# A change to a kernel

A Trainium2 kernel in raw Bass. Each change is traced through the code before it is run; then its result is given, and at the end why.

## The inputs

From the reference program:

~~~python
kernel_name = 'mk_sandwich_d1_jaxref_r4_c9ff54'
~~~

The reference program's inputs, by name, type and shape:

~~~text
L0_attn_x: float32 [8, 512, 256]
L0_attn_in_proj_w: float32 [512, 256]
L0_attn_conv_w: float32 [512, 4]
L0_attn_x_proj_w: float32 [33, 512]
L0_attn_dt_proj_w: float32 [512, 1]
L0_attn_dt_proj_b: float32 [512]
L0_attn_A_log: float32 [512, 16]
L0_attn_D: float32 [512]
L0_attn_out_proj_w: float32 [256, 512]
L0_attn_norm_w: float32 [256]
L0_attn_norm_b: float32 [256]
L0_ffn_gate_w: float32 [256, 8]
L0_ffn_sh_gate: float32 [256, 512]
L0_ffn_sh_up: float32 [256, 512]
L0_ffn_sh_down: float32 [512, 256]
L0_ffn_rt_gate: float32 [8, 256, 512]
L0_ffn_rt_up: float32 [8, 256, 512]
L0_ffn_rt_down: float32 [8, 512, 256]
~~~

## The kernel

This version passes the check below. Parts that the changes do not touch are left out, as marked.

~~~python
from contextlib import ExitStack
import numpy as np
import concourse.bass as bass
from concourse import mybir
from concourse.alu_op_type import AluOpType as ALU
F32 = mybir.dt.float32
BF16 = mybir.dt.bfloat16
I32 = mybir.dt.int32
U32 = mybir.dt.uint32
ACT = mybir.ActivationFunctionType
AX = mybir.AxisListType
P = 128
# ... lines 13 to 15 left out
def build(nc, x, winT, conv_w, xprojT, dt_w, dt_b, A_log, D, woutT, norm_w, norm_b,
          gate_w, sh_gate, sh_up, sh_down, rt_gate, rt_up, rt_down, out):
    NB, L, DIM = x.shape
    DIN = winT.shape[1]
    N = A_log.shape[1]
    TAPS = conv_w.shape[1]
    KC = DIM // P
    C = DIN // P
    J = L // P
    NT = NB * J
    TOK = NB * L
    E, _, FF = rt_gate.shape
    FC = FF // P
    SLOT_TILES = (TOK + E * (P - 1)) // P
    CL = C * L
    H = 2
# ... lines 32 to 39 stand in the diff
    SUM_LAG = 3
# ... lines 41 to 48 stand in the diff
    x1_d = nc.dram_tensor("x1_rows", (TOK, DIM), F32).ap()
    xn_d = nc.dram_tensor("xn_rows", (TOK, DIM), F32).ap()
    xnT_d = nc.dram_tensor("xn_columns", (NB, P, KC * L), F32).ap()
    xs_d = nc.dram_tensor("slot_in", (SLOT_TILES * P, DIM), F32).ap()
    y_d = nc.dram_tensor("slot_out", (SLOT_TILES * P, DIM), F32).ap()
    bc_d = nc.dram_tensor("bc_rows", (NB, 2 * N, L), F32).ap()
    ysh_d = nc.dram_tensor("shared_rows", (TOK, DIM), F32).ap()
    ctx = ExitStack()
    with ctx:
        def sb(name, shape, dt=F32, where=ctx):
            return where.enter_context(nc.sbuf_tensor(name, shape, dt))
        def sem(name):
            return ctx.enter_context(nc.semaphore(name))
        ps = [ctx.enter_context(nc.psum_tensor(f"bank{i}", [P, 512], F32)) for i in range(2)]
        psB, psF = ps
        psX = ctx.enter_context(nc.psum_tensor("psX", [P, C, L], F32))
        psY = ctx.enter_context(nc.psum_tensor("psY", [P, H, L], F32))
# ... lines 66 to 73 left out
        shg = sb("shg", [P, KC, FF])
        shu = sb("shu", [P, KC, FF])
        shd = sb("shd", [P, FC, DIM])
        A = ExitStack()
# ... lines 78 to 91 left out
        acc = sb("acc", [P, C, L], where=A)
        tmp = sb("tmp", [P, C, L], where=A)
# ... lines 94 to 102 left out
        xnTb = sb("xnTb", [P, KC, L], where=A)
        prow = [sb(f"prow{i}", [P, L], where=A) for i in range(2)]
# ... lines 105 to 111 left out
        sga = sb("sga", [P, FC, L], where=A)
# ... lines 113 to 119 left out
        M = ctx.enter_context(ExitStack())
# ... lines 121 to 130 left out
        ysh = sb("ysh", [P, NT, DIM], where=M)
# ... lines 132 to 134 left out
        MS = ExitStack()
        ctx.enter_context(MS)
        actS = [sb(f"actS{i}", [P, FC, L], where=MS) for i in range(2)]
        xg = [sb(f"xg{i}", [P, KC, L], where=MS) for i in range(2)]
# ... lines 139 to 190 left out
        b_bcast = sem("b_bcast")
        b_loaded = [sem(f"b_loaded{i}") for i in range(PN // CG)]
        c_loaded = [sem(f"c_loaded{i}") for i in range(2)]
        e_gate = sem("early_gate_ready")
        e_gate_kept = sem("early_gate_kept")
        e_silu = sem("early_silu")
        e_up = sem("early_up_ready")
        e_act = sem("early_act")
        e_down = sem("early_down_ready")
# ... lines 200 to 205 stand in the diff
        dve_bx = sem("dve_bx")
        scanned = sem("scanned")
# ... lines 208 to 224 left out
        proj_ready = sem("proj_ready")
        prow_kept = sem("prow_kept")
# ... lines 227 to 236 left out
        dt_ready = sem("dt_ready")
# ... lines 238 to 242 left out
        x1_half = sem("x1_half")
        xn_ready = sem("xn_ready")
        xnT_ready = sem("xnT_ready")
        xnT_copied = sem("xnT_copied")
# ... lines 247 to 251 left out
        sh_loaded = sem("shared_weights_loaded")
# ... lines 253 to 264 left out
        xg_loaded = [sem(f"xg_loaded{i}") for i in range(2)]
        s_up = sem("shared_up_ready")
# ... lines 267 to 293 left out
        yshb_v = ysh_d.rearrange("(b j p) c -> b p j c", p=P, j=J)
        ysht_v = ysh_d.rearrange("(t p) c -> p t c", p=P)
# ... lines 296 to 304 left out
        def _(sp):
# ... lines 306 to 319 left out
            for h in range(H):
                for r in range(2):
                    for o in range(2):
                        first = ((2 * h + (o if r == 0 else 1 - o)) * 2 + r) * HP
                        sp.dma_start(wout[o * HP:(o + 1) * HP, 2 * h + r], woutT[first:first + HP]).then_inc(consts, 16)
            for dst, src in ((shg, sh_gate), (shu, sh_up), (shd, sh_down)):
                sp.dma_start(dst[:], src.rearrange("(k p) n -> p k n", p=P)).then_inc(sh_loaded, 16)
# ... lines 327 to 331 left out
            def load_b(f, par, g):
# ... lines 333 to 339 stand in the diff
                g, slot = k % CS, k % 2
                if not (isinstance(f, int) and f == 0 and k < 2):
                    sp.wait_ge(weighted, Q * f + CG * (k - 1))
                src = rows(f)[:, N + CG * g:N + CG * (g + 1)]
                sp.dma_start(cbc[:, CG * slot:CG * (slot + 1)], src.broadcast_to([P, CG, L])).then_inc(c_loaded[slot], 16)
            def iteration(i, par, do_lead, do_front, do_scan, do_back):
                b, f = i - 1, i + 1
                if do_lead:
                    next_x(i + 2)
                if do_back:
                    if not (isinstance(b, int) and b == 0):
                        sp.wait_ge(xn_stored, 16 * b)
                        sp.wait_ge(xnT_ready, KC * b)
                    sp.dma_start(xr[:], pick(xb_v, b)).then_inc(xres_loaded, 16)
                if do_scan:
                    for k in range(1, 5):
                        load_c(i, k)
                if do_front:
                    sp.wait_ge(prow_kept, f + 1)
                    sp.dma_start(rows(f).rearrange("a r t -> (a r) t"), prow[1 - par][0:2 * N]).then_inc(rows_stored, 16)
                if do_scan:
                    load_c(i, 5)
                if do_front:
                    load_b(f, 1 - par, 0)
                if do_scan:
                    load_c(i, 6)
                    load_c(i, 7)
                if do_back:
                    sp.wait_ge(x1_half, 2 * (b + 1))
                    sp.dma_start(pick(x1b_v, b), ao[:]).then_inc(x1_stored, 16)
                if do_front:
                    load_b(f, 1 - par, 1)
# ... lines 372 to 378 stand in the diff
                if do_front:
                    load_c(f, 0)
                if do_back:
                    sp.wait_ge(xnT_copied, KC * (b + 1))
                    sp.dma_start(xnT_d[bass.ds(b, 1)].rearrange("a p c -> p (a c)"),
                                 xnTb[:].rearrange("p k t -> p (k t)")).then_inc(xnT_kept, 16)
            iteration(-1, 1, True, True, False, False)
            sp.wait_ge(zeroed, 1)
            sp.dma_start(xs_d.rearrange("(t p) c -> p t c", p=P),
                         ao[:, 0:1].broadcast_to([P, SLOT_TILES, DIM])).then_inc(slots_zeroed, 16)
            iteration(0, 0, True, True, True, False)
            iteration(1, 1, True, True, True, True)
            for i in range(2, NB - 2):
# ... lines 392 to 403 stand in the diff
                sp.dma_start(wg[:, e], rt_gate[e].rearrange("(k p) n -> p k n", p=P)).then_inc(rt_loaded, 16)
# ... lines 405 to 412 left out
            def load_residual(dst, h):
                for g in range(NB // 2):
# ... lines 415 to 422 stand in the diff
                    load_slots(s + i + 2, i)
# ... lines 424 to 428 left out
            def store_out(q, i, src, first):
                sp.wait_ge(f_ready, q + 1)
                sp.dma_start(outp_v[bass.ds(q, 1)].rearrange("a p h c -> p (a h) c"),
                             src[:, bass.ds(2 * (q - first), 2), :]).then_inc(f_stored[i], 16)
# ... lines 433 to 440 left out
        def _(pool):
# ... lines 442 to 446 left out
            def inject(i, par, q):
                h, n = divmod(q, N)
                k = i * Q + q
                if h == 0:
                    if n % (2 * CG) == 0:
                        pool.wait_ge(b_loaded[n // (2 * CG)], 16 * (i + 1))
                    if n == 0:
                        pool.wait_ge(xh_ready, i + 1)
                if not (isinstance(k, int) and k < RB):
                    pool.wait_ge(scanned, k - RB + 1)
                nc.gpsimd.tensor_tensor(bx[q % RB][:], xh[par][:, h * CH:(h + 1) * CH],
                                        bbc[:, n // 2].unsqueeze(1).broadcast_to([P, CH, L]),
                                        ALU.mult).then_inc(pool_bx, 1)
            def weigh(i, q):
# ... lines 461 to 467 left out
                nc.gpsimd.tensor_tensor(w[:], w[:], cbc[:, n % (2 * CG)].unsqueeze(1).broadcast_to([P, CH, L]),
                                        ALU.mult).then_inc(weighted, 1)
            def loss(f, par):
                pool.wait_ge(soft_ready, f + 1)
# ... lines 472 to 478 stand in the diff
                            inject(i + 1, 1 - par, q + RB - Q)
                    weigh(i, q)
                    if do_front and q == 20:
                        loss(i + 1, 1 - par)
            for q in range(0, RB, 2):
# ... lines 484 to 523 left out
        def _(act):
# ... lines 525 to 544 left out
            def lead(f, par, q):
# ... lines 546 to 548 left out
                if q == 30:
                    if not (isinstance(f, int) and f == 0):
                        act.wait_ge(dt_ready, C * f)
# ... lines 552 to 554 left out
            def front(f, par, q):
# ... lines 556 to 564 left out
                if q == 10:
                    act.wait_ge(conv_done, C * (f + 1))
                    if not (isinstance(f, int) and f < 2):
                        act.wait_ge(y_kept, H * (f - 1))
                    nc.scalar.activation(xh[par][:], acc[:], ACT.Silu).then_inc(xh_ready, 1)
                if q in (12, 13):
                    act.wait_ge(dtin_ready, f + 1)
                    act.wait_ge(xh_ready, f + 1)
                    for c in (0, 1) if q == 12 else (2, 3):
                        last = nc.scalar.activation(acc[:, c], psF[:], ACT.Identity,
                                                    scale=dtw[:, c:c + 1], bias=dtb[:, c:c + 1])
# ... lines 576 to 585 stand in the diff
                if q == 16:
                    act.wait_ge(u_ready, f + 1)
                    nc.scalar.activation(lt[:], tmp[:], ACT.Identity, bias=1.0).then_inc(sf, 1)
                if q == 17:
                    act.wait_ge(sf, 2 * f + 2)
                    nc.scalar.activation(lt[:], lt[:], ACT.Identity, bias=mone[:]).then_inc(lt_ready, 1)
# ... lines 592 to 594 left out
                if q == 22:
                    act.wait_ge(loss_ready, f + 1)
                    nc.scalar.activation(dt[par][:], tmp[:], ACT.Square, scale=HALF_ROOT).then_inc(sq_ready, 1)
                if q == 23:
                    nc.scalar.activation(acc[:], acc[:], ACT.Relu).then_inc(relu_ready, 1)
                if q in (25, 26, 27, 28):
                    c = q - 25
                    act.wait_ge(dt_summed, C * f + c + 1)
                    nc.scalar.activation(dt[par][:, c], psF[:], ACT.Identity).then_inc(dt_ready, 1)
            def back(b, q):
                if q == 5:
                    act.wait_ge(mv_ready[0], b + 1)
                    moments(0, b, mv[0])
                if q == 7:
                    act.wait_ge(xres_loaded, 16 * (b + 1))
                    if not (isinstance(b, int) and b == 0):
                        act.wait_ge(x1_stored, 16 * b)
                    else:
                        act.wait_ge(slots_zeroed, 16)
                    apply(0, ao, xr, range(J)).then_inc(h0_ready, 1)
                if q == 10:
                    act.wait_ge(y_kept, H * (b + 1))
                    nc.scalar.activation(yv[:], yv[:], ACT.Silu).then_inc(ys_ready, 1)
                if q == 20:
                    act.wait_ge(mv_ready[1], b + 1)
                    moments(1, b, mv[1])
                if q in (21, 23):
                    h = q // 2 - 10
                    if h == 0:
                        if not (isinstance(b, int) and b == 0):
                            act.wait_ge(logit_kept, b)
                    else:
                        act.wait_ge(x1_half, 2 * b + 1)
                    apply(1, x1_bank, ao, (2 * h, 2 * h + 1)).then_inc(x1_normed, 1)
                if q == 26:
                    act.wait_ge(mv_ready[2], b + 1)
                    moments(2, b, mv[2])
                    apply(2, xr, ao, (0, 1))
                if q == 27:
                    apply(2, xr, ao, (2, 3)).then_inc(xn_ready, 1)
                if q in (29, 30):
                    k = q - 29
                    if k == 0 and not (isinstance(b, int) and b == 0):
                        act.wait_ge(xnT_kept, 16 * b)
# ... lines 639 to 658 stand in the diff
                    act.wait_ge(oproj_ready, 2 * b)
                for r in range(2):
                    last = nc.scalar.activation(yv[:, 2 * h + r], psY[:, r], ACT.Identity)
                last.then_inc(y_kept, 1)
            def decays(i, par, q):
                h, n = divmod(q, N)
                if not (isinstance(i, int) and i == 0 and q < RD):
                    act.wait_ge(scanned, i * Q + q - RD + 1)
                if n == 0:
                    act.wait_ge(dt_ready, C * i + CH * (h + 1))
                for c in range(CH):
                    e = nc.scalar.activation(decay[q % RD][:, c, 1:L], dt[par][:, h * CH + c, 1:L], ACT.Exp,
                                             scale=aneg[:, h * CH + c, n:n + 1])
# ... lines 672 to 677 stand in the diff
                    elif do_front:
                        decays(i + 1, 1 - par, q + RD - Q)
                    if do_back and q == SUM_LAG - 1:
                        keep_y(i - 1, 1)
                    if do_scan and q == N + SUM_LAG - 1:
                        keep_y(i, 0)
                    if do_front:
# ... lines 685 to 692 stand in the diff
                        act.wait_ge(mv0_ready, i + 1)
                        nc.scalar.activation(mv[0][:].rearrange("p j a -> p (j a)"),
                                             mv0[par][:].rearrange("p j a -> p (j a)"),
                                             ACT.Identity).then_inc(mv_ready[0], 1)
                    if do_lead:
                        lead(i + 2, par, q)
            def first_front():
                A, B = slice(0, CH), slice(CH, C)
# ... lines 701 to 704 left out
                def silu(c):
                    act.wait_ge(conv_done, c + 1)
                    nc.scalar.activation(xh[0][:, c], acc[:, c], ACT.Silu).then_inc(
# ... lines 708 to 713 left out
                def absolute(h, part):
                    act.wait_ge(z_done if h else z_half, 1)
                    nc.scalar.activation(tmp[:, part], acc[:, part], ACT.Abs).then_inc(sf if h else abs_half, 1)
# ... lines 717 to 768 left out
                act.wait_ge(proj_ready, 1)
                nc.scalar.activation(prow[0][:], psF[:], ACT.Identity).then_inc(prow_kept, 1)
# ... lines 771 to 788 left out
                act.wait_ge(dt_ready, C)
                apply(3, h1, xin, range(J)).then_inc(h1_ready, 1)
            first_front()
            iteration(0, 0, True, True, True, False, False)
            iteration(1, 1, True, True, True, True, False)
# ... lines 794 to 807 stand in the diff
            nc.scalar.activation(score[:], mx[:], ACT.Sigmoid).then_inc(score_ready, 1)
            def sh_silu(g, c):
                u = g * FC + c
                act.wait_ge(s_up, u + 1)
                if not (isinstance(u, int) and u < 2):
                    act.wait_ge(s_act, u - 1)
                nc.scalar.activation(sg[c % 2][:], psX[:, c % 2], ACT.Silu).then_inc(s_silu, 1)
# ... lines 815 to 826 stand in the diff
            def rt_silu(s, i):
                act.wait_ge(r_up, s + 1)
                if not (isinstance(s, int) and s < 2):
                    act.wait_ge(r_act, s - 1)
                nc.scalar.activation(sg[i][:], psX[:, i], ACT.Silu).then_inc(r_silu, 1)
            def rt_out(s, i):
# ... lines 833 to 835 left out
                nc.scalar.activation(yo[i][:], (psF, psG)[i][:, 0:DIM], ACT.Identity).then_inc(yo_ready, 1)
                act.wait_ge(yo_ready, s + 1)
                act.dma_start(pick(yt_v, s), yo[i][:]).then_inc(yo_stored[i], 16)
            act.wait_ge(s_kept, 2 * LATE)
# ... lines 840 to 854 left out
            def fin(q, i):
                act.wait_ge(f_mv, q + 1)
                nc.scalar.activation(fln[i][:], fmv[i][:, :, 1], ACT.Ln, bias=epsc[:])
                nc.scalar.activation(fnm[i][:], fmv[i][:, :, 0], ACT.Identity, scale=-1.0).then_inc(f_rs, 1)
# ... lines 859 to 876 left out
        def _(dve):
# ... lines 878 to 924 left out
            def back(b, q):
                if q in (16, 18):
                    h = q // 2 - 8
                    dve.wait_ge(h0_ready, b + 1)
                    dve.wait_ge(oproj_ready, 2 * b + h + 1)
                    half = ao[:, 2 * h:2 * h + 2].rearrange("p a c -> p (a c)")
                    nc.vector.tensor_tensor(half, psF[:], half, ALU.add).then_inc(ao_done, 1)
                if q == 18:
                    dve.wait_ge(ao_done, 2 * b + 2)
                    stats(1, cb, b, ao, mv[1], mv_ready[1])
                if q in (22, 24):
                    h = q // 2 - 11
                    if h == 0:
                        dve.wait_ge(xres_loaded, 16 * (b + 1))
                    dve.wait_ge(x1_normed, 2 * b + h + 1)
                    rows = slice(2 * h, 2 * h + 2)
                    nc.vector.tensor_tensor(ao[:, rows].rearrange("p a c -> p (a c)"), psF[:],
                                            xr[:, rows].rearrange("p a c -> p (a c)"),
                                            ALU.add).then_inc(x1_half, 1)
# ... lines 944 to 949 stand in the diff
                nc.vector.tensor_tensor(sga[:, c], psB[:], sga[:, c], ALU.mult).then_inc(e_act, 1)
            def choose(b):
                dve.wait_ge(logit_ready, b + 1)
                nc.vector.tensor_copy(logits[:, bass.ds(b * J, J), :].rearrange("p j e -> p (j e)"),
# ... lines 954 to 968 stand in the diff
                nc.vector.tensor_tensor_scan(st[q % RS][:].rearrange("p c t -> p (c t)"),
# ... lines 970 to 983 stand in the diff
                        choose(i - 2)
                    if do_front:
                        front(i + 1, 1 - par, q)
                    if do_lead:
                        lead(i + 2, par, q)
            def first_front():
# ... lines 990 to 1017 left out
                nc.vector.tensor_scalar(aneg[:], alog[:], -1.0, None, ALU.mult).then_inc(setup, 1)
# ... lines 1019 to 1028 left out
                                                   op1=ALU.min).then_inc(min_done, 1)
            first_front()
# ... lines 1031 to 1038 stand in the diff
                back(NB - 1, q)
                if q == 20:
# ... lines 1041 to 1062 left out
            def sh_act(g, gp, c):
                u = g * FC + c
                dve.wait_ge(s_silu, u + 1)
                if c == 0 and not (isinstance(g, int) and g < 2):
                    dve.wait_ge(s_down, 2 * (g - 1))
                nc.vector.tensor_tensor(actS[gp][:, c], sg[c % 2][:], psX[:, 2 + c % 2], ALU.mult).then_inc(s_act, 1)
# ... lines 1069 to 1092 left out
            def scale_rows(b):
                dve.wait_ge(xrow_loaded[b], 16)
                dve.wait_ge(score_ready, 1)
                nc.vector.tensor_tensor(xrow[b], xrow[b],
                                        score[:, b * J:(b + 1) * J].unsqueeze(2).broadcast_to([P, J, DIM]),
# ... lines 1098 to 1106 stand in the diff
                    dve.wait_ge(r_up, s - 1)
                nc.vector.tensor_copy(xsT[i][:].rearrange("p k t -> p (k t)"), psB[:, 0:KC * P]).then_inc(xsT_copied, 1)
            def rt_act(s, i):
                dve.wait_ge(r_silu, s + 1)
                if not (isinstance(s, int) and s < 2):
                    dve.wait_ge(actT_ready, s - 1)
                nc.vector.tensor_tensor(actN[i][:], sg[i][:], psX[:, 2 + i], ALU.mult).then_inc(r_act, 1)
# ... lines 1114 to 1118 left out
            dve.wait_ge(s_down, 2 * LATE)
# ... lines 1120 to 1137 left out
            def fin_sum(q, i):
                dve.wait_ge(gathered[i], (32 // FRING) * (q - i) + 32)
                nc.vector.tensor_tensor(fy[i][:], fy[i][:], ysh[:, bass.ds(2 * q, 2), :], ALU.add).then_inc(f_chain, 1)
# ... lines 1141 to 1149 left out
            def fin_out(q, i, dst, first):
                dve.wait_ge(f_normed, q + 1)
                pair = dst[:, bass.ds(2 * (q - first), 2), :]
# ... lines 1153 to 1159 stand in the diff
            for q in range(NQ):
                if q == NQ // 2:
# ... lines 1162 to 1166 left out
        def _(pe):
            pe.wait_ge(ident_made, 2)
            def first_front():
# ... lines 1170 to 1192 left out
                last.then_inc(proj_ready, 1)
# ... lines 1194 to 1211 left out
            def front(f, par, q):
# ... lines 1213 to 1241 left out
                if q == 14:
# ... lines 1243 to 1246 left out
                    last.then_inc(proj_ready, 1)
                if q in (25, 26, 27, 28):
# ... lines 1249 to 1251 left out
                    if c:
                        pe.wait_ge(dt_ready, C * f + c)
                    else:
                        pe.wait_ge(prow_kept, f + 1)
                        if f >= 2:
                            pe.wait_ge(x1_half, 2 * (f - 1))
                    nc.tensor.matmul(psF[:], ident[:], acc[:, c], start=True, stop=False)
                    nc.tensor.matmul(psF[:], ident[:], tmp[:, c], start=False, stop=False)
                    nc.tensor.matmul(psF[:], minus[:], lt[:, c], start=False, stop=True).then_inc(dt_summed, 1)
            def back(b, q, do_front):
                if q in (15, 17):
                    h = q // 2 - 7
                    pe.wait_ge(ys_ready, b + 1)
                    if h == 1:
# ... lines 1266 to 1272 stand in the diff
                            last = nc.tensor.matmul(psF[:, (j % 2) * DIM:(j % 2 + 1) * DIM],
                                                    yv[:, c, j * P:(j + 1) * P], wout[:, c],
                                                    start=(c == 0), stop=(c == C - 1))
                    last.then_inc(oproj_ready, 1)
                if q in (29, 30):
                    k = q - 29
                    pe.wait_ge(xn_ready, b + 1)
                    if k == 1:
# ... lines 1281 to 1286 stand in the diff
                        last = nc.tensor.transpose(psF[:, j * P:(j + 1) * P], xr[:, j, k * P:(k + 1) * P], ident[:])
                    last.then_inc(xnT_ready, 1)
            def choose(b):
                pe.wait_ge(xnT_copied, KC * (b + 1))
                if b < NB - 1:
                    pe.wait_ge(ao_done, 2 * (b + 2))
                for j in range(J):
                    for k in range(KC):
                        last = nc.tensor.matmul(psF[:, j * E:(j + 1) * E], xnTb[:, k, j * P:(j + 1) * P],
                                                gw[:, k], start=(k == 0), stop=(k == KC - 1))
                last.then_inc(logit_ready, 1)
            def spread_b(i, par, q):
                n = q % N
# ... lines 1300 to 1306 stand in the diff
                if q in (1, 3, 5, 7, 13, 15, 17, 19):
                    gate = q < 10
                    c = q // 2 if gate else (q - 13) // 2
                    if q == 1:
                        pe.wait_ge(sh_loaded, 16 * 3)
                        pe.wait_ge(xnT_copied, KC * (e + 1))
                        if e:
                            pe.wait_ge(e_kept, J * e)
                    w = shg if gate else shu
                    for k in range(KC):
                        last = nc.tensor.matmul(psB[:], w[:, k, c * P:(c + 1) * P], xnTb[:, k],
                                                start=(k == 0), stop=(k == KC - 1))
                    last.then_inc(e_gate if gate else e_up, 1)
                if q in (21, 23, 25, 27):
                    j = (q - 21) // 2
                    pe.wait_ge(e_act, FC * (e + 1))
                    for c in range(FC):
                        last = nc.tensor.matmul(psB[:, 0:DIM], sga[:, c, j * P:(j + 1) * P], shd[:, c],
                                                start=(c == 0), stop=(c == FC - 1))
                    last.then_inc(e_down, 1)
            def early_taken(e, q):
                if q in (1, 3, 5, 7):
                    pe.wait_ge(e_gate_kept, FC * e + q // 2 + 1)
                if q in (13, 15, 17, 19):
# ... lines 1331 to 1336 stand in the diff
                        half = slice(r * HP, (r + 1) * HP)
                        o = r if c == 0 else 1 - r
                        done = nc.tensor.matmul(psY[o * HP:(o + 1) * HP, r], weights(half, c), src[half, c],
                                                start=first, stop=last_)
                return done
            def total(i, par, q):
                h, n = divmod(q, N)
                pe.wait_ge(weighted, i * Q + q + 1)
                if n == 0 and not (isinstance(i, int) and i == 0 and h == 0):
                    pe.wait_ge(y_kept, H * i + h)
                if n == 0:
                    tiles(xh[par][:, h * CH:(h + 1) * CH], lambda half, c: dD[half, h * CH + c], True, False)
# ... lines 1349 to 1374 stand in the diff
            first_front()
            iteration(0, 0, True, True, False)
            iteration(1, 1, True, True, True)
            for i in range(2, NB - 2):
                iteration(i, i % 2, True, True, True)
# ... lines 1380 to 1388 left out
            def sh_up_(g, c, i):
                u = g * FC + c
                if c == 0:
                    pe.wait_ge(xg_loaded[i], 8 * (g - i) + 16)
                if not (isinstance(u, int) and u < 2):
                    pe.wait_ge(s_act, u - 1)
                for w, bank in ((shg, psX[:, c % 2]), (shu, psX[:, 2 + c % 2])):
                    for k in range(KC):
                        last = nc.tensor.matmul(bank, w[:, k, c * P:(c + 1) * P], xg[i][:, k],
                                                start=(k == 0), stop=(k == KC - 1))
                last.then_inc(s_up, 1)
            pe.wait_ge(y_kept, H * NB)
# ... lines 1401 to 1406 left out
            def sh_down_(g, gp):
                pe.wait_ge(s_act, (g + 1) * FC)
                for j in range(J):
                    if j % 2 == 0 and not (isinstance(g, int) and g == 0):
                        pe.wait_ge(s_kept, 2 * g + j // 2 - 1)
                    for c in range(FC):
                        last = nc.tensor.matmul((psF, psG)[j // 2][:, (j % 2) * DIM:(j % 2 + 1) * DIM],
                                                actS[gp][:, c, j * P:(j + 1) * P], shd[:, c],
# ... lines 1415 to 1424 stand in the diff
                    pe.wait_ge(xsT_copied, s)
# ... lines 1426 to 1514 left out
~~~

## The check

Each version is built for the chip and then run in the instruction-level simulator with its race detector on. The run must end, and the outputs must be finite and agree with the reference within bounds. A version can fail by a data race, a semaphore race, a deadlock, NaN or inf, wrong values, a read of memory that it has not written, or a refusal by the build. The simulator fills memory that was never written with NaN and refuses most reads of bytes that still belong to an earlier tile.

## Change 1, to the kernel above

~~~diff
--- before.py
+++ after.py
@@ -32,8 +32,11 @@
     CH = C // H
     Q = H * N
     PN = N // 2
-    PQ = H * PN
+    BY_POOL = [q % 2 == 0 and q not in (30,) for q in range(Q)]
+    PQ = sum(BY_POOL)
     DQ = Q - PQ
+    NTH_P = [sum(BY_POOL[:q]) for q in range(Q + 1)]
+    NTH_D = [q - sum(BY_POOL[:q]) for q in range(Q + 1)]
     RD = 2
     RB = 4
     RS = 8
@@ -41,8 +44,9 @@
     EARLY_AT = (1, 3, 5, 7, 13, 15, 17, 19, 21, 23, 25, 27)
     CG = 4
     CS = N // CG
-    LATE = 2
-    EARLY = NB - LATE
+    LAST = NB - 3
+    LATE_B = (NB - 4, NB - 2, NB - 1)
+    LATE = len(LATE_B)
     HP = P // 2
     FRING = 8
     G3 = 2 * N
@@ -200,6 +204,14 @@
         e_kept = sem("early_kept")
         e_stored = sem("early_stored")
         ysh_loaded = sem("ysh_loaded")
+        l_gate = sem("last_gate_ready")
+        l_gate_kept = sem("last_gate_kept")
+        l_silu = sem("last_silu")
+        l_up = sem("last_up_ready")
+        l_act = sem("last_act")
+        l_down = sem("last_down_ready")
+        l_kept = sem("last_kept")
+        l_stored = sem("last_stored")
         rows_stored = sem("rows_stored")
         decay_ready = sem("decay_ready")
         pool_bx = sem("pool_bx")
@@ -333,7 +345,7 @@
                 if g == 0:
                     sp.wait_ge(rows_stored, 16 * (f + 1))
                 if not (isinstance(f, int) and f == 0):
-                    sp.wait_ge(pool_bx, PQ * (f - 1) + PN + CG * (g + 1))
+                    sp.wait_ge(pool_bx, PQ * (f - 1) + NTH_P[N + 2 * CG * (g + 1)])
                 src = rows(f)[:, 0:N].rearrange("a (m two) t -> a two m t", two=2)[:, 0, CG * g:CG * (g + 1)]
                 sp.dma_start(bbc[:, CG * g:CG * (g + 1)], src.broadcast_to([P, CG, L])).then_inc(b_loaded[g], 16)
             def load_c(f, k):
@@ -372,7 +384,7 @@
                 if do_back:
                     sp.wait_ge(xn_ready, b + 1)
                     sp.dma_start(pick(xnb_v, b), xr[:]).then_inc(xn_stored, 16)
-                if do_scan and not (isinstance(i, int) and i < 2):
+                if do_scan and 2 <= i <= NB - 3:
                     e = i - 2
                     sp.wait_ge(e_kept, J * (e + 1))
                     sp.dma_start(pick(yshb_v, e), ystage[:]).then_inc(e_stored, 16)
@@ -392,12 +404,15 @@
                 iteration(i, i % 2, True, True, True, True)
             iteration(NB - 2, 0, False, True, True, True)
             iteration(NB - 1, 1, False, False, True, True)
+            sp.wait_ge(l_kept, 2)
+            sp.dma_start(yshb_v[LAST],
+                         tmp[:, 0:2].rearrange("p h (a d) -> p (h a) d", d=DIM)).then_inc(l_stored, 16)
             iteration(NB, 0, False, False, False, True)
             sp.wait_ge(xnT_kept, 16 * NB)
             sp.wait_ge(x1_stored, 16 * NB)
             sp.wait_ge(xn_stored, 16 * NB)
             sp.wait_ge(logit_kept, NB)
-            sp.dma_start(xg[1][:].rearrange("p k t -> p (k t)"), xnT_d[NB - 1]).then_inc(xg_loaded[1], 16)
+            sp.dma_start(xg[1][:].rearrange("p k t -> p (k t)"), xnT_d[LATE_B[1]]).then_inc(xg_loaded[1], 16)
             for b in range(NB):
                 sp.dma_start(xrow[b], xnb_v[b]).then_inc(xrow_loaded[b], 16)
             for e in range(E):
@@ -415,8 +430,10 @@
                     rows = slice((h * NB // 2 + g) * J, (h * NB // 2 + g + 1) * J)
                     sp.dma_start(dst[:, g * J:(g + 1) * J, :], x1t_v[:, rows, :]).then_inc(f_loaded[h], 16)
             load_residual(fx0, 0)
-            sp.wait_ge(e_stored, 16 * EARLY)
-            sp.dma_start(ysh[:, 0:EARLY * J, :], ysht_v[:, 0:EARLY * J, :]).then_inc(ysh_loaded, 16)
+            sp.wait_ge(e_stored, 16 * (NB - 4))
+            sp.dma_start(ysh[:, 0:LATE_B[0] * J, :], ysht_v[:, 0:LATE_B[0] * J, :]).then_inc(ysh_loaded, 16)
+            sp.wait_ge(l_stored, 16)
+            sp.dma_start(ysh[:, LAST * J:(LAST + 1) * J, :], yshb_v[LAST]).then_inc(ysh_loaded, 16)
             with sp.Fori(0, SLOT_TILES - 4, 2) as s:
                 for i in range(2):
                     sp.wait_ge(xsT_ready, s + i + 1)
@@ -472,7 +489,7 @@
                 nc.gpsimd.tensor_tensor(lt[:], lt[:], dt[par][:], ALU.subtract).then_inc(loss_ready, 1)
             def iteration(i, par, do_front):
                 for q in range(Q):
-                    if q % 2 == 0:
+                    if BY_POOL[(q + RB) % Q]:
                         if q + RB < Q:
                             inject(i, par, q + RB)
                         elif do_front:
@@ -576,10 +593,10 @@
                     if q == 13:
                         last.then_inc(z_done, 1)
                 if q == 14:
+                    act.wait_ge(proj_ready, f + 1)
+                    nc.scalar.activation(prow[par][:], psF[:], ACT.Identity).then_inc(prow_kept, 1)
                     act.wait_ge(z_done, f + 1)
                     nc.scalar.activation(tmp[:], acc[:], ACT.Abs).then_inc(sf, 1)
-                    act.wait_ge(proj_ready, f + 1)
-                    nc.scalar.activation(prow[par][:], psF[:], ACT.Identity).then_inc(prow_kept, 1)
                 if q == 15:
                     act.wait_ge(sf, 2 * f + 1)
                     nc.scalar.activation(tmp[:], tmp[:], ACT.Exp, scale=-1.0).then_inc(u_ready, 1)
@@ -639,20 +656,32 @@
                         act.wait_ge(logit_ready, b)
                     act.wait_ge(xnT_ready, KC * b + k + 1)
                     nc.scalar.activation(xnTb[:, k], psF[:], ACT.Identity).then_inc(xnT_copied, 1)
+            def early_silu(e):
+                act.wait_ge(e_gate_kept, FC * (e + 1))
+                nc.scalar.activation(sga[:], sga[:], ACT.Silu).then_inc(e_silu, 1)
             def early(e, q):
                 if q in (1, 3, 5, 7):
                     c = q // 2
                     act.wait_ge(e_gate, FC * e + c + 1)
                     nc.scalar.activation(sga[:, c], psB[:], ACT.Identity).then_inc(e_gate_kept, 1)
-                if q == 10:
-                    act.wait_ge(e_gate_kept, FC * (e + 1))
-                    nc.scalar.activation(sga[:], sga[:], ACT.Silu).then_inc(e_silu, 1)
                 if q in (21, 23, 25, 27):
                     j = (q - 21) // 2
                     act.wait_ge(e_down, J * e + j + 1)
                     if j == 0 and not (isinstance(e, int) and e == 0):
                         act.wait_ge(e_stored, 16 * e)
                     nc.scalar.activation(ystage[:, j], psB[:, 0:DIM], ACT.Identity).then_inc(e_kept, 1)
+            def last(q):
+                if q in (1, 2, 3, 4):
+                    c = q - 1
+                    act.wait_ge(l_gate, c + 1)
+                    nc.scalar.activation(acc[:, c], psF[:], ACT.Identity).then_inc(l_gate_kept, 1)
+                if q == 10:
+                    act.wait_ge(l_gate_kept, FC)
+                    nc.scalar.activation(acc[:], acc[:], ACT.Silu).then_inc(l_silu, 1)
+                if q in (26, 28):
+                    h = q // 2 - 13
+                    act.wait_ge(l_down, h + 1)
+                    nc.scalar.activation(tmp[:, h], psF[:], ACT.Identity).then_inc(l_kept, 1)
             def keep_y(b, h):
                 act.wait_ge(summed, b * Q + (h + 1) * N)
                 if h == 0 and not (isinstance(b, int) and b == 0):
@@ -672,6 +701,8 @@
                 e.then_inc(decay_ready, 1)
             def iteration(i, par, do_lead, do_front, do_scan, do_back, do_early=True):
                 for q in range(Q):
+                    if do_early:
+                        early(i - 2, q)
                     if q + RD < Q:
                         if do_scan:
                             decays(i, par, q + RD)
@@ -685,8 +716,10 @@
                         front(i + 1, 1 - par, q)
                     if do_back:
                         back(i - 1, q)
-                    if do_early:
-                        early(i - 2, q)
+                    if do_early and q == 10:
+                        early_silu(i - 2)
+                    if not do_front:
+                        last(q)
                     if q == 10 and (do_front or do_back):
                         ln_exp_tables()
                     if do_scan and q == 8:
@@ -794,14 +827,14 @@
             with act.Fori(2, NB - 3, 2) as i:
                 iteration(i, 0, True, True, True, True)
                 iteration(i + 1, 1, True, True, True, True)
-            iteration(NB - 2, 0, False, True, True, True)
-            iteration(NB - 1, 1, False, False, True, True)
+            iteration(NB - 2, 0, False, True, True, True, False)
+            iteration(NB - 1, 1, False, False, True, True, False)
             keep_y(NB - 1, 1)
             for q in range(11):
                 back(NB - 1, q)
             ln_exp_tables()
             act.wait_ge(xnT_kept, 16 * (NB - 1))
-            act.dma_start(xg[0][:].rearrange("p k t -> p (k t)"), xnT_d[NB - 2]).then_inc(xg_loaded[0], 16)
+            act.dma_start(xg[0][:].rearrange("p k t -> p (k t)"), xnT_d[LATE_B[0]]).then_inc(xg_loaded[0], 16)
             for q in range(11, Q):
                 back(NB - 1, q)
             act.wait_ge(mx_ready, 1)
@@ -815,12 +848,16 @@
             def sh_keep(g):
                 for h in range(2):
                     act.wait_ge(s_down, 2 * g + h + 1)
-                    first = (EARLY + g) * J + 2 * h
+                    first = LATE_B[g] * J + 2 * h
                     nc.scalar.activation(ysh[:, first:first + 2, :].rearrange("p a c -> p (a c)"),
                                          (psF, psG)[h][:], ACT.Identity).then_inc(s_kept, 1)
             for g in range(LATE):
                 for c in range(FC):
                     sh_silu(g, c)
+                if g + 2 < LATE:
+                    act.wait_ge(s_up, FC * (g + 1))
+                    act.dma_start(xg[g % 2][:].rearrange("p k t -> p (k t)"),
+                                  xnT_d[LATE_B[g + 2]]).then_inc(xg_loaded[g % 2], 16)
                 if g:
                     sh_keep(g - 1)
             sh_keep(LATE - 1)
@@ -944,6 +981,10 @@
                 if q == 25:
                     dve.wait_ge(x1_half, 2 * (b + 1))
                     stats(2, cb, b, ao, mv[2], mv_ready[2])
+            def last_act(c):
+                dve.wait_ge(l_silu, 1)
+                dve.wait_ge(l_up, c + 1)
+                nc.vector.tensor_tensor(acc[:, c], psF[:], acc[:, c], ALU.mult).then_inc(l_act, 1)
             def early_act(e, c):
                 dve.wait_ge(e_silu, e + 1)
                 dve.wait_ge(e_up, FC * e + c + 1)
@@ -954,15 +995,15 @@
                                       psF[:, 0:J * E]).then_inc(logit_kept, 1)
             def inject(i, par, q):
                 h, n = divmod(q, N)
-                dve.wait_ge(b_bcast, i * DQ + q // 2 + 1)
+                dve.wait_ge(b_bcast, i * DQ + NTH_D[q] + 1)
                 nc.vector.tensor_tensor(bx[q % RB][:], xh[par][:, h * CH:(h + 1) * CH],
                                         psB[:].unsqueeze(1).broadcast_to([P, CH, L]), ALU.mult).then_inc(dve_bx, 1)
             def scan(i, q):
                 k = i * Q + q
-                if q % 2 == 0:
-                    dve.wait_ge(pool_bx, i * PQ + q // 2 + 1)
+                if BY_POOL[q]:
+                    dve.wait_ge(pool_bx, i * PQ + NTH_P[q] + 1)
                 else:
-                    dve.wait_ge(dve_bx, i * DQ + q // 2 + 1)
+                    dve.wait_ge(dve_bx, i * DQ + NTH_D[q] + 1)
                 dve.wait_ge(decay_ready, k + 1)
                 if not (isinstance(k, int) and k < RS):
                     dve.wait_ge(summed, k - RS + 1)
@@ -970,14 +1011,16 @@
                                              decay[q % RD].rearrange("p c t -> p (c t)"),
                                              bx[q % RB][:].rearrange("p c t -> p (c t)"),
                                              0.0, ALU.mult, ALU.add).then_inc(scanned, 1)
-            def iteration(i, par, do_lead, do_front, do_scan, do_back, do_choose=True):
+            def iteration(i, par, do_lead, do_front, do_scan, do_back, do_choose=True, do_early=False):
                 for q in range(Q):
                     if do_scan:
                         scan(i, q)
-                        if q % 2 == 0:
+                        if q + 1 < Q and not BY_POOL[q + 1]:
                             inject(i, par, q + 1)
-                    if do_choose and q in (13, 15, 17, 19):
+                    if do_early and q in (13, 15, 17, 19):
                         early_act(i - 2, (q - 13) // 2)
+                    if do_scan and not do_front and q in (12, 13, 14, 15):
+                        last_act(q - 12)
                     if do_back:
                         back(i - 1, q)
                     if do_choose and q == 20:
@@ -1031,8 +1074,8 @@
             iteration(0, 0, True, True, True, False, False)
             iteration(1, 1, True, True, True, True, False)
             with dve.Fori(2, NB - 3, 2) as i:
-                iteration(i, 0, True, True, True, True)
-                iteration(i + 1, 1, True, True, True, True)
+                iteration(i, 0, True, True, True, True, True, True)
+                iteration(i + 1, 1, True, True, True, True, True, True)
             iteration(NB - 2, 0, False, True, True, True)
             iteration(NB - 1, 1, False, False, True, True)
             for q in range(Q):
@@ -1098,9 +1141,9 @@
                                         ALU.mult).then_inc(xrow_scaled, 1)
             scale_rows(0)
             for u in range(2, LATE * FC):
-                scale_rows(u - 1)
-                sh_act(u // FC, u // FC, u % FC)
-            scale_rows(NB - 1)
+                if u - 1 < NB:
+                    scale_rows(u - 1)
+                sh_act(u // FC, u // FC % 2, u % FC)
             def copy_xsT(s, i):
                 dve.wait_ge(xsT_ready, s + 1)
                 if not (isinstance(s, int) and s < 2):
@@ -1153,7 +1196,7 @@
                 nc.vector.tensor_tensor(pair, fy[i][:], pair, ALU.add).then_inc(f_ready, 1)
             NQ = NT // 2
             LAG = 2
-            dve.wait_ge(ysh_loaded, 16)
+            dve.wait_ge(ysh_loaded, 32)
             for q in range(LAG):
                 fin_sum(q, q)
             dve.wait_ge(f_loaded[0], 16 * (NB // 2))
@@ -1266,7 +1309,9 @@
                         pe.wait_ge(ao_done, 2 * b + 1)
                     elif do_front:
                         pe.wait_ge(prow_kept, b + 3)
-                    elif b > 0:
+                    elif b == NB - 2:
+                        pe.wait_ge(l_act, FC)
+                    else:
                         pe.wait_ge(xnT_copied, KC * b)
                     for j in (2 * h, 2 * h + 1):
                         for c in range(C):
@@ -1281,6 +1326,8 @@
                         pe.wait_ge(xnT_copied, KC * b + 1)
                     elif do_front:
                         pe.wait_ge(dt_ready, C * (b + 3))
+                    elif b == NB - 2:
+                        pe.wait_ge(l_kept, 2)
                     else:
                         pe.wait_ge(x1_half, 2 * b + 2)
                     for j in range(J):
@@ -1300,7 +1347,7 @@
                 if q == 1:
                     pe.wait_ge(prow_kept, i + 1)
                 if not (isinstance(i, int) and i == 0 and q == 1):
-                    pe.wait_ge(dve_bx, i * DQ + q // 2)
+                    pe.wait_ge(dve_bx, i * DQ + NTH_D[q])
                 nc.tensor.matmul(psB[:], ident[:, n:n + 1].broadcast_to([P, P]), prow[par][:],
                                  start=True, stop=True).then_inc(b_bcast, 1)
             def early(e, q):
@@ -1331,6 +1378,38 @@
                     pe.wait_ge(e_act, FC * e + (q - 13) // 2 + 1)
                 if q in (21, 23, 25, 27):
                     pe.wait_ge(e_kept, J * e + (q - 21) // 2 + 1)
+            def last(q):
+                if q in (0, 1, 2, 3, 11, 12, 13, 14):
+                    gate = q < 4
+                    c = q if gate else q - 11
+                    if q == 0:
+                        pe.wait_ge(sh_loaded, 16 * 3)
+                        pe.wait_ge(xnT_copied, KC * (LAST + 1))
+                        pe.wait_ge(dt_ready, C * NB)
+                    elif gate:
+                        pe.wait_ge(l_gate_kept, c)
+                    elif c == 0:
+                        pe.wait_ge(l_gate_kept, FC)
+                    else:
+                        pe.wait_ge(l_act, c)
+                    w = shg if gate else shu
+                    for k in range(KC):
+                        done = nc.tensor.matmul(psF[:], w[:, k, c * P:(c + 1) * P], xnTb[:, k],
+                                                start=(k == 0), stop=(k == KC - 1))
+                    done.then_inc(l_gate if gate else l_up, 1)
+                if q in (25, 27):
+                    h = q // 2 - 12
+                    pe.wait_ge(l_act, FC)
+                    if h == 0:
+                        pe.wait_ge(x1_half, 2 * (NB - 1))
+                    else:
+                        pe.wait_ge(l_kept, 1)
+                    for j in (2 * h, 2 * h + 1):
+                        for c in range(FC):
+                            done = nc.tensor.matmul(psF[:, (j % 2) * DIM:(j % 2 + 1) * DIM],
+                                                    acc[:, c, j * P:(j + 1) * P], shd[:, c],
+                                                    start=(c == 0), stop=(c == FC - 1))
+                    done.then_inc(l_down, 1)
             def tiles(src, weights, first, last_):
                 for c in range(CH):
                     for r in range(2):
@@ -1349,26 +1428,30 @@
                 tiles(st[q % RS], lambda half, c: ident[half, half], False, n == N - 1).then_inc(summed, 1)
             def iteration(i, par, do_front, do_scan, do_back):
                 for q in range(Q):
-                    if do_scan and i >= 2:
-                        if q in EARLY_AT:
-                            pe.wait_ge(dve_bx, i * DQ + q // 2 + 1)
-                            early(i - 2, q)
-                        if q - 1 in EARLY_AT:
-                            early_taken(i - 2, q - 1)
-                            spread_b(i, par, q + 1)
-                    if q % 2 == 1 and not (do_scan and i >= 2 and q in EARLY_AT):
+                    do_early = do_scan and 2 <= i <= NB - 3
+                    if do_early and q in EARLY_AT:
+                        pe.wait_ge(dve_bx, i * DQ + NTH_D[q + 1])
+                        early(i - 2, q)
+                    elif do_early and q - 1 in EARLY_AT:
+                        early_taken(i - 2, q - 1)
+                        spread_b(i, par, q + 1)
+                    elif not BY_POOL[(q + 2) % Q]:
                         if q + 2 < Q:
                             if do_scan:
                                 spread_b(i, par, q + 2)
                         elif do_front:
                             spread_b(i + 1, 1 - par, q + 2 - Q)
+                    if do_back and q in (15, 17):
+                        back(i - 1, q, do_front)
                     if do_scan and q >= SUM_LAG:
                         total(i, par, q - SUM_LAG)
                     elif do_back:
                         total(i - 1, 1 - par, q + Q - SUM_LAG)
                     if do_front:
                         front(i + 1, 1 - par, q)
-                    if do_back:
+                    else:
+                        last(q)
+                    if do_back and q not in (15, 17):
                         back(i - 1, q, do_front)
                     if q == 19 and i >= 2:
                         choose(i - 2)
@@ -1415,10 +1498,14 @@
                                                 start=(c == 0), stop=(c == FC - 1))
                     if j % 2:
                         last.then_inc(s_down, 1)
-            for u in range(2, LATE * FC):
+            for u in range(2, 2 * FC):
                 sh_up_(u // FC, u % FC, u // FC)
             sh_down_(0, 0)
-            sh_down_(1, 1)
+            for g in range(2, LATE):
+                for c in range(FC):
+                    sh_up_(g, c, g % 2)
+                sh_down_(g - 1, (g - 1) % 2)
+            sh_down_(LATE - 1, (LATE - 1) % 2)
             def xsT_(s, i):
                 pe.wait_ge(xsl_loaded[i], 8 * (s - i) + 16)
                 if not (isinstance(s, int) and s == 0):
~~~

### Trace

1. The diff, in order.
- Constants: `BY_POOL`, `PQ`, `DQ`, `NTH_P`, `NTH_D` move step q=30 from Pool to DVE. `LAST = NB - 3`, `LATE_B` and `LATE` = 3 replace `EARLY`.
- Eight semaphores `l_*` are added.
- SP: the wait in `load_b` changes, the range of early stores changes, tmp is stored to `yshb_v[LAST]`, and the sources of xg and the `ysh` loads change.
- Pool: the `inject` condition changes.
- ACT: the q=14 order is swapped. `early` moves to the head of the step, `early_silu` is split off, and `last` is new (acc, tmp, psF). `sh_keep` and the xg reload change.
- DVE: `last_act` is new, `inject` and `scan` counts use the tables, `early_act` gets its own flag, and `ysh_loaded` becomes 32.
- PE: waits in `back` and `spread_b` change, `last` is new (psF), the dispatch of `early`, `early_taken` and `spread_b` becomes one if/elif chain, `back` at q=15 and 17 moves ahead of `total`, and the late loop runs over three blocks.

2. Numbers. `load_c(i, k)` covers k = 0..7 in groups of CG=4, so Q=32, and with H=2, N=16. `BY_POOL` is true for even q except 30, so PQ=15 and DQ=17. The entries used below are NTH_D[29]=14, NTH_D[30]=15, NTH_D[31]=16, NTH_D[32]=17.

3. `load_b` waits `PQ * (f - 1) + NTH_P[N + 2 * CG * (g + 1)]`. For g=0 this is NTH_P[24]=12, and for g=1 NTH_P[32]=15. Pool's uses q=16..22 make the count 12 and q=24, 26, 28 make it 15. The counts cover the last bbc readers.

4. Pool trips. At q=26, `BY_POOL[30]` is false and nothing is emitted. At q=28, `BY_POOL[0]` is true and step 0 of i+1 is emitted. Pool therefore gives 15 increments per iteration, as `scan` expects: scan 28 waits NTH_P[28]+1 = 15. Is bx slot 2 safe, now that DVE writes step 30 there? Scan 26 waited for Pool's earlier write and precedes DVE's write. Pool's next write to that slot, step 2 of i+1, waits `scanned` for (i+1)·32 - 1, which includes scan 30. The slot is ordered across the two engines.

5. DVE trips. After scan q it injects q+1 when `not BY_POOL[q + 1]`. So q=28 gives inject 29, q=29 gives inject 30, and q=30 gives inject 31. Their waits on `b_bcast` are i·17 + 15, + 16 and + 17. PE must supply 17 broadcasts per iteration, in the order 1, 3, ..., 29, 30, 31.

6. PE without early work (i=0, i=1). The first two branches are false, so `elif not BY_POOL[(q + 2) % Q]` decides. At q=27 it spreads 29, at q=28 spreads 30, at q=29 spreads 31, and at q=31 spreads step 1 of i+1. The wait of step 30 is `dve_bx` ≥ i·17+15, which is inject 29, the last reader of psB. The count is 17 and these iterations balance. The spread of step 1 of iteration 0 lies in left-out lines, unchanged in form by the diff.

7. PE with early work (2 ≤ i ≤ NB-3). Does the chain still emit step 30? `EARLY_AT` ends at 27.
- q=26: 25 is in `EARLY_AT`, so `early_taken(25)` and `spread_b(27)`.
- q=27: it is in `EARLY_AT`, so `early(i - 2, 27)` only.
- q=28: q-1=27 is in `EARLY_AT`, so the second branch runs `early_taken(27)` and `spread_b(i, par, q + 1)`, which is step 29. The third branch, the only place that would spread step 30, is an `elif` and is skipped.
- q=29: 29 and 28 are both outside `EARLY_AT`, so the third branch spreads 31.
- q=30: (32 % 32) = 0 belongs to Pool, so nothing is spread.
Step 30 is not emitted anywhere. `spread_b` carries one matmul with one `b_bcast` increment, and `early_taken` holds only waits, so neither makes up the missing count.

8. The consequence at i=2, base 34. Before step 30, PE has incremented `b_bcast` to 34+15=49 (odd steps 1..29). DVE completes inject 29, so `dve_bx` = 49. After scan 29, DVE reaches inject 30 and waits `b_bcast` ≥ 34+15+1 = 50. PE at q=29 reaches `spread_b(i, par, 31)`, which waits `dve_bx` ≥ 34 + NTH_D[31] = 50. That increment belongs to inject 30. Each waits for the other, and PE program order puts no other `spread_b` ahead of that wait. Nobody else increments either semaphore in the printed lines.

9. Is iteration 2 an early one? PE runs `range(2, NB - 2)` and DVE loops `Fori(2, NB - 3, 2)` in pairs. The load of `ysh[:, 0:LATE_B[0] * J]` needs NB > 4 to be non-empty, and the even pairing then gives NB ≥ 6. So i=2 satisfies `2 <= i <= NB - 3`.

10. Does anything fail before that point? ACT's q=14 swap still waits `proj_ready` before reading psF and `z_done` before Abs. PE `back` at q=15 waits `ys_ready`, raised at ACT q=10; at q=17 it waits `ao_done` 2b+1, which DVE raises at q=16. Step 17 is spread at PE q=15 or 16, ahead of that wait, so DVE can get there. ACT's earlier `early` at q=1 waits `e_gate` from PE q=1, which waits inject 1. That inject needs scan 0, whose decays ACT issued in the previous iteration. No cycle or unordered access shows there.

11. Remaining places: `last` on psF runs only in iterations NB-2 and NB-1, after the stop. Its chain is l_gate → l_gate_kept → l_silu → l_up → l_act → l_down → l_kept. `ysh_loaded` at 32 matches two DMAs of 16. The late loop reloads xg[0] after `s_up` ≥ FC, once its readers are done. None of these is reached.

12. Weighing: the missing broadcast of step 30 is certain on every schedule, since it follows from Python-time branching. At i=2, DVE should stop at inject 30 and PE at the spread of step 31, with ACT, Pool and SP starving behind them. The forecast is a deadlock.

Verdict before the run: it deadlocks (chance of passing: 3 in 100).

### Result

The version deadlocked.

~~~text
DeadlockException: Deadlock detected!
simulate(): machine quiescent with 28 timeline(s) still parked — deadlock:
  Core 0: PE waits for DVE, DVE waits for PE.
  The program has branches, so an instruction said to be still to come may never run.
  Core 0: PE is stuck at I-6777 (Matmult, kernel.py:1351): dve_bx (Sem145) is 49 and must be >= 50. DVE I-4099 (TensorTensor, kernel.py:999) adds 1 on each pass of its loop, and DVE is stuck in that loop at I-4528; 67 more instructions would add to it.
  Core 0: DVE is stuck at I-4528 (TensorTe
~~~

## Trying a fix

Steps 7 and 8 found it. The message's PE at 49, needing 50, is the step 31 matmul, whose `dve_bx` increment inject 30 owes; DVE is parked in a TensorTensor at kernel.py:999, cut off there. PE must also spread step 30 at q=28, after step 29.

~~~diff
--- before.py
+++ after.py
@@ -1436,5 +1436,5 @@
                         early_taken(i - 2, q - 1)
                         spread_b(i, par, q + 1)
-                    elif not BY_POOL[(q + 2) % Q]:
+                    if not BY_POOL[(q + 2) % Q] and not (do_early and q in EARLY_AT):
                         if q + 2 < Q:
                             if do_scan:
~~~

Early iterations now emit steps 29 and 30 at q=28 and step 31 at q=29, which makes 17; at the other even q the step two ahead belongs to Pool, so nothing doubles. The wait for inject 29 matches iterations 0 and 1. The main risk is a hidden fault in the last iterations: `tmp` is stored by DMA and its bytes may be reused before `l_stored` is awaited. Chance of passing: 77 in 100.

The patched version passed the check.

The pass confirms that one added broadcast of step 30 in each early iteration ends the deadlock; the patched version was not run on a chip. The patch cures the fault and gives up nothing of the change. The forecast's reuse of `tmp` bytes was a guess at a left-out layout, and the run reported no such fault.

## Why change 1 failed

The rule is in the code: two in-order waits each need the other. PE's wait on `dve_bx` before step 31 assumes that step 30 was already broadcast, so every path through an iteration of PE's dispatch has to emit it once, ahead of step 31.

The kernel before the change had only odd DVE steps and separate `if` statements in place of the chain, so no broadcast was lost. A chip would hang too (not run); the Trainium skill's page "Debugging Trainium Hangs" names unsatisfiable semaphore waits as a usual cause.

The trace in hindsight. Steps 7 and 8 decided it, and both hold.

Step 11 is false in "runs only in iterations NB-2 and NB-1": ACT and DVE run NB-2 with `do_front` True, and the new code needs `not do_front`, so there it runs in NB-1 alone. PE's call for NB-2 is among the left-out lines. The chain in step 11 is also not strictly serial: the first `l_up` waits `l_gate_kept`, not `l_silu`, and `l_act` waits for both `l_silu` and `l_up`.

The deadlock's counts settle that iteration 2 is an early one and that no earlier failure is met. Step 6 rested on left-out lines for the first broadcast of iteration 0; the count of 49 agrees with it. The patched version also ran the places that step 11 lists, and the check reported no fault there.

To carry over. When a change moves one step of an alternating schedule to another engine, list every q at which the supplier emits its step, in each branch of an `if`/`elif` chain, and compare that count with the consumer's waits.
